# A change to a kernel

A Trainium2 kernel in Tile for eight cores. Each change is traced through the code before it is run; then its result is given, and at the end why.

## The inputs

From the reference program:

~~~python
kernel_name = 'mk_adaln_d1_jaxref_r8_272dc4'
~~~

The reference program's inputs, by name, type and shape, before any split over the cores:

~~~text
L0_attn_x: bfloat16 [8, 256, 256]
L0_attn_rms1_w: bfloat16 [256]
L0_attn_rms2_w: bfloat16 [256]
L0_attn_Wq: bfloat16 [256, 1536]
L0_attn_Wk: bfloat16 [256, 1536]
L0_attn_Wv: bfloat16 [256, 3072]
L0_attn_Wa: bfloat16 [256, 32]
L0_attn_Wb: bfloat16 [256, 32]
L0_attn_Wg: bfloat16 [256, 3072]
L0_attn_dt_bias: bfloat16 [32]
L0_attn_A_log: bfloat16 [32]
L0_attn_conv_q_w: bfloat16 [1536, 4]
L0_attn_conv_k_w: bfloat16 [1536, 4]
L0_attn_conv_v_w: bfloat16 [3072, 4]
L0_attn_gnorm_w: bfloat16 [96]
L0_attn_Wo: bfloat16 [3072, 256]
L0_attn_W1: bfloat16 [256, 704]
L0_attn_W3: bfloat16 [256, 704]
L0_attn_W2: bfloat16 [704, 256]
L0_ffn_gate_w: bfloat16 [256, 8]
L0_ffn_w1: bfloat16 [8, 256, 128]
L0_ffn_b1: bfloat16 [8, 128]
L0_ffn_w2: bfloat16 [8, 128, 256]
L0_ffn_b2: bfloat16 [8, 256]
L0_ffn_shared_w1: bfloat16 [256, 256]
L0_ffn_shared_b1: bfloat16 [256]
L0_ffn_shared_w2: bfloat16 [256, 256]
L0_ffn_shared_b2: bfloat16 [256]
L0_c: bfloat16 [8, 256]
L0_wmod: bfloat16 [256, 1536]
~~~

## The kernel

This version passes the check below. Parts that the changes do not touch are left out, as marked.

~~~python
from contextlib import ExitStack
from concourse import bass, mybir
F32 = mybir.dt.float32
BF = mybir.dt.bfloat16
I32 = mybir.dt.int32
AF = mybir.ActivationFunctionType
ALU = mybir.AluOpType
AX = mybir.AxisListType
CORES = ("core_a", "core_b", "hbm")
T, D = 256, 256
H, DK, DV = 32, 48, 96
NG, GH = 8, 4
INTER = 704
RMS_EPS = 1e-5
L2_EPS = 1e-6
LN_EPS = 1e-5
def input_shard_spec():
    return {
        "L0_attn_x": (CORES, None, None),
        "L0_c": (CORES, None),
    }
def kernel(tc, ins, outs):
    nc = tc.nc
    out = outs[0][:, :, :]
    ins = {k: v[tuple(slice(None) for _ in v.shape)] for k, v in ins.items()}
    es = ExitStack()
    with es:
        const = es.enter_context(tc.tile_pool(name="const", bufs=1))
        work = es.enter_context(tc.tile_pool(name="work", bufs=2))
        grp = es.enter_context(tc.tile_pool(name="grp", bufs=1))
        rot = es.enter_context(tc.tile_pool(name="rot", bufs=3))
        psum = es.enter_context(tc.tile_pool(name="psum", bufs=2, space=bass.MemoryType.PSUM))
        _body(tc, nc, ins, out, const, work, grp, rot, psum)
def _body(tc, nc, ins, out, const, work, grp, rot, psum):
    NOSYNC = mybir.DependencyInfo(mybir.DependencyClass.NoSync, mybir.DependencyReason.DATA)
    V, S, G, PE = nc.vector, nc.scalar, nc.gpsimd, nc.tensor
    class Bank:
        def __init__(self, shape, dtype=F32, tag="d", bufs=4):
            self.t = psum.tile(shape, dtype, name="ps_" + tag, tag=tag, bufs=bufs)
            self.last = None
        def mm(self, o, lhsT, rhs, start=True, stop=True):
            i = PE.matmul(o, lhsT=lhsT, rhs=rhs, start=start, stop=stop, skip_group_check=True)
            self._chain(i)
        def tr(self, o, in_, ident):
            self._chain(PE.transpose(o, in_, ident))
        def _chain(self, i):
            if self.last is not None:
                tc.add_manual_dep(i.ins, self.last, NOSYNC, reason="bank order")
            self.last = i.ins.name
    def rsqrt(x, n, tag):
        y = work.tile([128, n], F32, name=tag + "y", tag=f"rsy{n}")
        t = work.tile([128, n], F32, name=tag + "t", tag=f"rst{n}")
        V.tensor_scalar(y[:].bitcast(I32), x.bitcast(I32), -0.5, 1597463007.0, ALU.mult, ALU.add)
        for it in range(3):
            V.tensor_tensor(t[:], x, y[:], ALU.mult)
            V.scalar_tensor_tensor(t[:], t[:], -0.5, y[:], ALU.mult, ALU.mult)
            V.scalar_tensor_tensor(x if it == 2 else y[:], t[:], 1.5, y[:], ALU.add, ALU.mult)
    def bc(ap, shape):
        return ap.to_broadcast(shape)
    xt = const.tile([128, 2, 256], BF, name="xt")
    nc.sync.dma_start(out=xt[:], in_=ins["L0_attn_x"][0].rearrange("(a p) d -> p a d", p=128))
    ct = const.tile([128, 2], BF, name="ct")
    nc.sync.dma_start(out=ct[:], in_=ins["L0_c"][0].rearrange("(k p) -> p k", p=128))
    wmod = grp.tile([128, 2, 1536], BF, name="wmod", tag="wmod", bufs=1)
    wmod_d = ins["L0_wmod"].rearrange("(k p) n -> p k n", p=128)
    nc.sync.dma_start(out=wmod[:, :, 0:512], in_=wmod_d[:, :, 0:512])
    nc.sync.dma_start(out=wmod[:, :, 512:1536], in_=wmod_d[:, :, 512:1536])
    wab = const.tile([128, 2, 64], BF, name="wab")
    nc.sync.dma_start(out=wab[:, :, 0:32], in_=ins["L0_attn_Wa"].rearrange("(k p) n -> p k n", p=128))
    nc.sync.dma_start(out=wab[:, :, 32:64], in_=ins["L0_attn_Wb"].rearrange("(k p) n -> p k n", p=128))
    rms1 = const.tile([128, 2], BF, name="rms1")
    nc.sync.dma_start(out=rms1[:], in_=ins["L0_attn_rms1_w"].rearrange("(k p) -> p k", p=128))
    cwqk_in = const.tile([16, 2, 2, 192], BF, name="cwqk_in")
    nc.sync.dma_start(out=cwqk_in[:, 0], in_=ins["L0_attn_conv_k_w"].rearrange("(h r c) k -> h r (c k)", r=2, c=DK))
    nc.sync.dma_start(out=cwqk_in[:, 1], in_=ins["L0_attn_conv_q_w"].rearrange("(h r c) k -> h r (c k)", r=2, c=DK))
    cwv_in = const.tile([24, 512], BF, name="cwv_in")
    nc.sync.dma_start(out=cwv_in[:], in_=ins["L0_attn_conv_v_w"].rearrange("(i p) k -> i (p k)", p=128))
    dtb = const.tile([128, 32], BF, name="dtb")
    nc.sync.dma_start(out=dtb[:], in_=bc(ins["L0_attn_dt_bias"].unsqueeze(0), [128, 32]))
    alog = const.tile([128, 32], BF, name="alog")
    nc.sync.dma_start(out=alog[:], in_=bc(ins["L0_attn_A_log"].unsqueeze(0), [128, 32]))
# ... lines 82 to 85 left out
    def group_weights(g):
        wqk = grp.tile([128, 2, 2, 4, 2, 64], BF, name="wqk", bufs=2)
        st = grp.tile([128, 2, 2, 384], BF, name="wst", bufs=1)
        nc.sync.dma_start(out=st[:, 0], in_=wk_d[:, :, g * 384:(g + 1) * 384])
        nc.sync.dma_start(out=st[:, 1], in_=wq_d[:, :, g * 384:(g + 1) * 384])
        V.memset(wqk[:, :, :, :, :, 48:64], 0.0)
        for w in range(2):
            for k in range(2):
                V.tensor_copy(out=wqk[:, k, w, :, :, 0:48], in_=st[:, w, k].rearrange("p (h r c) -> p h r c", r=2, c=DK))
        wv = grp.tile([128, 2, 768], BF, name="wv", bufs=2)
        wg = grp.tile([128, 2, 768], BF, name="wg", bufs=2)
        nc.sync.dma_start(out=wv[:], in_=wv_d[:, :, g * 768:(g + 1) * 768])
        nc.sync.dma_start(out=wg[:], in_=wg_d[:, :, g * 768:(g + 1) * 768])
        return wqk, wv, wg
    gw = {0: group_weights(0), 1: group_weights(1)}
    wo = const.tile([128, 24, 256], BF, name="wo")
    wo_d = ins["L0_attn_Wo"].rearrange("(i p) n -> p i n", p=128)
    for i in range(2):
        nc.sync.dma_start(out=wo[:, i * 12:(i + 1) * 12], in_=wo_d[:, i * 12:(i + 1) * 12])
    gnw = const.tile([128, 3], BF, name="gnw")
    gn_d = ins["L0_attn_gnorm_w"].unsqueeze(1)
    for i, p0, p1, c0 in ((0, 0, 96, 0), (0, 96, 128, 0), (1, 0, 64, 32), (1, 64, 128, 0), (2, 0, 32, 64), (2, 32, 128, 0)):
        nc.sync.dma_start(out=gnw[p0:p1, i:i + 1], in_=gn_d[c0:c0 + p1 - p0])
    rms2 = const.tile([128, 2], BF, name="rms2")
    nc.sync.dma_start(out=rms2[:], in_=ins["L0_attn_rms2_w"].rearrange("(k p) -> p k", p=128))
    ones = const.tile([128, 128], BF, name="ones")
    V.memset(ones[:], 1.0)
    ident = const.tile([128, 128], BF, name="ident")
    G.affine_select(out=ident[:], in_=ones[:], pattern=[[1, 128]], compare_op=ALU.is_equal, fill=0.0, base=0, channel_multiplier=-1)
    triu = const.tile([128, 128], BF, name="triu")
    G.affine_select(out=triu[:], in_=ones[:], pattern=[[1, 128]], compare_op=ALU.is_ge, fill=0.0, base=0, channel_multiplier=-1)
    sfx = const.tile([128, 128], BF, name="sfx")
    G.affine_select(out=sfx[:], in_=ones[:], pattern=[[-1, 128]], compare_op=ALU.is_ge, fill=0.0, base=-1, channel_multiplier=1)
    blk1 = const.tile([128, 2], BF, name="blk1")
    V.memset(blk1[:], 0.0)
    V.memset(blk1[0:64, 0:1], 1.0)
    V.memset(blk1[64:128, 1:2], 1.0)
    neg = const.tile([128, 4, 128], BF, name="neg")
    V.memset(neg[:], 0.0)
    G.affine_select(out=neg[:], in_=neg[:], pattern=[[0, 4], [1, 128]], compare_op=ALU.is_ge, fill=-30000.0, base=0, channel_multiplier=-1)
    hsel = const.tile([4, 2, 128], BF, name="hsel")
    V.memset(hsel[:], 1.0)
    G.affine_select(out=hsel[:].rearrange("p a (r c) -> p (a r) c", r=2), in_=hsel[:].rearrange("p a (r c) -> p (a r) c", r=2),
                    pattern=[[1, 4], [0, 64]], compare_op=ALU.is_equal, fill=0.0, base=0, channel_multiplier=-1)
    wmask = const.tile([128, 7, 64], BF, name="wmask")
    V.memset(wmask[:], -1.0)
    for n in range(7):
        wm = wmask[:, n].rearrange("p (a b) -> p a b", b=1 << n)
        G.affine_select(out=wm, in_=wm, pattern=[[-(2 << n), 64 >> n], [0, 1 << n]], compare_op=ALU.is_ge, fill=0.0, base=-(1 << n), channel_multiplier=1)
        G.affine_select(out=wm, in_=wm, pattern=[[2 << n, 64 >> n], [0, 1 << n]], compare_op=ALU.is_ge, fill=0.0, base=(2 << n) - 1, channel_multiplier=-1)
    Wbuf = [[const.tile([128, 8, 128], BF, name=f"Wn{i}_{n}") for n in range(7)] for i in range(2)]
    for i in range(2):
        for n in range(7):
            G.memset(Wbuf[i][n][:].bitcast(F32), 0.0)
    dsel = const.tile([96, 32], BF, name="dsel")
    for i in range(3):
        G.affine_select(out=dsel[32 * i:32 * i + 32], in_=ones[32 * i:32 * i + 32, 0:32], pattern=[[1, 32]], compare_op=ALU.is_equal, fill=0.0, base=0, channel_multiplier=-1)
    dL = [const.tile([128, 128], BF, name=f"dL{c}") for c in range(2)]
    dR = [const.tile([128, 32, 128], BF, name=f"dR{c}", tag=f"dR{c}") for c in range(2)]
    for c in range(2):
        S.copy(out=dR[c][0:96], in_=bc(dsel[:].unsqueeze(2), [96, 32, 128]))
        V.memset(dL[c][96:128], 1.0)
    cps = Bank([128, 2, 4, 16], BF)
    cwqk = const.tile([128, 16, 2, 4], BF, name="cwqk")
    V.memset(cwqk[:], 0.0)
    for w in range(2):
        for r in range(2):
            v = cwqk_in[:, w, r].rearrange("h (c k) -> h c k", k=4)
            for k in range(4):
                cps.tr(cps.t[r * 64:r * 64 + 48, w, k], v[:, :, k], ident[0:16, 0:16])
    for r in range(2):
        V.tensor_copy(out=cwqk[r * 64:r * 64 + 48], in_=cps.t[r * 64:r * 64 + 48].rearrange("p w k h -> p h w k"))
    cps = Bank([128, 4, 24], BF)
    cwv = const.tile([128, 24, 4], BF, name="cwv")
    v = cwv_in[:].rearrange("i (c k) -> i c k", k=4)
    for k in range(4):
        cps.tr(cps.t[:, k], v[:, :, k], ident[0:24, 0:24])
    V.tensor_copy(out=cwv[:], in_=cps.t[:].rearrange("p k i -> p i k"))
    cth = work.tile([128, 2], F32, name="cth")
    S.activation(cth[:], ct[:], AF.Tanh, scale=0.5)
    V.tensor_scalar(cth[:], cth[:], 0.5, 0.5, ALU.mult, ALU.add)
    cs = work.tile([128, 2], F32, name="cs")
    V.tensor_tensor(cs[:], cth[:], ct[:], ALU.mult)
    csb = const.tile([128, 2, 128], BF, name="csb")
    V.tensor_copy(out=csb[:], in_=bc(cs[:].unsqueeze(2), [128, 2, 128]))
    mod = const.tile([128, 6, 256], F32, name="mod")
    def mod_part(i):
        b = Bank([128, 512])
        for k in range(2):
            b.mm(b.t[:], csb[:, k], wmod[:, k, i * 512:(i + 1) * 512], start=k == 0, stop=k == 1)
        V.tensor_copy(out=mod[:, 2 * i:2 * i + 2], in_=b.t[:].rearrange("p (a d) -> p a d", a=2))
    def one_plus(i):
        V.tensor_scalar(mod[:, i], mod[:, i], 1.0, None, ALU.add)
    def clamp(i):
        both = work.tile([128, 2, 256], F32, name="clamp", tag="h2", bufs=1)
        a, s = both[:, 0], both[:, 1]
        V.scalar_tensor_tensor(a, mod[:, i], -1.0, mod[:, i], ALU.mult, ALU.max)
        V.tensor_scalar(a, a, 0.25, None, ALU.max)
        V.tensor_scalar(s, mod[:, i], 0.0, 2.0, ALU.is_ge, ALU.mult)
        V.tensor_scalar(s, s, -1.0, None, ALU.add)
        V.tensor_tensor(mod[:, i], a, s, ALU.mult)
    mod_part(0)
    one_plus(1)
    def ln_stats(src, tagp):
        st = work.tile([128, 6], F32, name=tagp + "st")
        V.bn_stats(out=st[:], in_=src)
        mv = work.tile([128, 2], F32, name=tagp + "mv")
        V.bn_aggr(out=mv[:], in_=st[:])
        return mv
    def layernorm_mod(dst, src, scale_i, shift_i, tagp):
        mv = ln_stats(src, tagp)
        rs = work.tile([128, 1], F32, name=tagp + "rs")
        V.tensor_scalar(rs[:], mv[:, 1:2], LN_EPS, None, ALU.add)
        rsqrt(rs[:], 1, tagp)
        V.tensor_scalar(dst, src, mv[:, 0:1], rs[:], ALU.subtract, ALU.mult)
        V.tensor_tensor(dst, dst, mod[:, scale_i], ALU.mult)
        V.tensor_tensor(dst, dst, mod[:, shift_i], ALU.add)
    def rms_scale(src, tagp):
        mv = ln_stats(src, tagp)
        ms = work.tile([128, 1], F32, name=tagp + "ms")
        V.tensor_tensor(ms[:], mv[:, 0:1], mv[:, 0:1], ALU.mult)
        V.tensor_tensor(ms[:], ms[:], mv[:, 1:2], ALU.add)
        V.tensor_scalar(ms[:], ms[:], RMS_EPS, None, ALU.add)
        rsqrt(ms[:], 1, tagp)
        return ms
    def transposed(dst, src, wcol):
        for k in range(2):
            b = Bank([128, 256], BF)
            for c in range(2):
                b.tr(b.t[:, c * 128:(c + 1) * 128], src[:, c, k * 128:(k + 1) * 128], ident[:])
            if wcol is None:
                V.tensor_copy(out=dst[:, k], in_=b.t[:])
            else:
                V.tensor_scalar(dst[:, k], b.t[:], wcol[:, k:k + 1], None, ALU.mult)
    h = const.tile([128, 2, 256], F32, name="h", tag="h")
    hr = work.tile([128, 2, 256], BF, name="hr", tag="ff", bufs=1)
    for c in range(2):
        layernorm_mod(h[:, c], xt[:, c], 1, 0, "ln1")
        ms = rms_scale(h[:, c], "r1")
        V.tensor_scalar(hr[:, c], h[:, c], ms[:], None, ALU.mult)
    hT = const.tile([128, 2, 256], BF, name="hT")
    rms1f = const.tile([128, 2], F32, name="rms1f")
    V.tensor_copy(out=rms1f[:], in_=rms1[:])
    rms2f = const.tile([128, 2], F32, name="rms2f")
    V.tensor_copy(out=rms2f[:], in_=rms2[:])
    transposed(hT, hr, rms1f)
    bab = Bank([128, 2, 64])
    for c in range(2):
        for k in range(2):
            bab.mm(bab.t[:, c], hT[:, k, c * 128:(c + 1) * 128], wab[:, k], start=k == 0, stop=k == 1)
    sp = work.tile([128, 2, 32], F32, name="sp")
    V.tensor_tensor(sp[:], bab.t[:, :, 0:32], bc(dtb[:].unsqueeze(1), [128, 2, 32]), ALU.add)
    beta = const.tile([128, 2, 32], F32, name="beta")
    S.activation(beta[:], bab.t[:, :, 32:64], AF.Tanh, scale=0.5)
    V.tensor_scalar(beta[:], beta[:], 0.5, 0.5, ALU.mult, ALU.add)
    S.activation(sp[:], sp[:], AF.Softplus)
    ea = work.tile([128, 32], F32, name="ea")
    S.activation(ea[:], alog[:], AF.Exp)
    gg = work.tile([128, 2, 32], F32, name="gg")
    V.tensor_tensor(gg[:], sp[:], bc(ea[:].unsqueeze(1), [128, 2, 32]), ALU.mult)
    V.tensor_scalar(gg[:], gg[:], -1.0, -88.0, ALU.mult, ALU.max)
    gp = const.tile([128, 2, 3, 32], BF, name="gp")
    gres = work.tile([128, 2, 32], F32, name="gres")
    V.tensor_copy(out=gp[:, :, 0], in_=gg[:])
    V.tensor_tensor(gres[:], gg[:], gp[:, :, 0], ALU.subtract)
    V.tensor_copy(out=gp[:, :, 1], in_=gres[:])
    V.tensor_tensor(gres[:], gres[:], gp[:, :, 1], ALU.subtract)
    V.tensor_copy(out=gp[:, :, 2], in_=gres[:])
    E = const.tile([128, 32, 2, 128], BF, name="E", tag="E")
# ... lines 255 to 259 left out
    ecum = const.tile([128, 2, 32], F32, name="ecum")
    S.activation(ecum[:], bcum.t[:], AF.Exp)
    for c in range(2):
        bG = Bank([96, 128])
        g3 = work.tile([128, 3, 3, 32], BF, name="g3")
        V.tensor_copy(out=g3[:], in_=bc(gp[:, c].unsqueeze(2), [128, 3, 3, 32]))
        for i in range(3):
            bG.mm(bG.t[:], g3[:, i].rearrange("p a h -> p (a h)"), triu[:], start=i == 0, stop=i == 2)
        par = work.tile([96, 128], BF, name="gpart", bufs=1)
        r1 = work.tile([96, 128], F32, name="gr1", bufs=1)
        V.tensor_copy(out=par[:], in_=bG.t[:])
        V.tensor_tensor(r1[:], bG.t[:], par[:], ALU.subtract)
        mid = work.tile([96, 128], BF, name="gmid", bufs=1)
        V.tensor_copy(out=mid[:], in_=r1[:])
        V.tensor_copy(out=par[32:64], in_=mid[32:64])
        V.tensor_tensor(r1[64:96], r1[64:96], mid[64:96], ALU.subtract)
        V.tensor_copy(out=par[64:96], in_=r1[64:96])
# ... lines 277 to 279 left out
    for g in range(NG):
        for c in range(2):
            for h0 in (g * GH,):
                b = Bank([128, 4, 128])
                b.mm(b.t[:], dL[c][0:99], dR[c][0:99, h0:h0 + 4], start=True, stop=False)
                b.mm(b.t[:], ident[:], neg[:], start=False, stop=True)
                S.activation(E[:, h0:h0 + 4, c], b.t[:], AF.Exp)
    w13 = const.tile([128, 2, 2, INTER], BF, name="w13", tag="dR0")
    nc.sync.dma_start(out=w13[:, 0], in_=ins["L0_attn_W1"].rearrange("(k p) n -> p k n", p=128))
    nc.sync.dma_start(out=w13[:, 1], in_=ins["L0_attn_W3"].rearrange("(k p) n -> p k n", p=128))
    gwt = const.tile([128, 2, 8], BF, name="gwt")
    nc.sync.dma_start(out=gwt[:], in_=ins["L0_ffn_gate_w"].rearrange("(k p) n -> p k n", p=128))
    late1 = const.tile([128, 4096], BF, name="late1", tag="dR1")
# ... lines 293 to 299 left out
    b1in = const.tile([10, 128], BF, name="b1in")
    nc.sync.dma_start(out=b1in[0:8], in_=ins["L0_ffn_b1"][:, :])
    nc.sync.dma_start(out=b1in[8:10], in_=ins["L0_ffn_shared_b1"].rearrange("(e n) -> e n", n=128))
    b2 = const.tile([8, 256], BF, name="b2")
    nc.sync.dma_start(out=b2[:], in_=ins["L0_ffn_b2"][:, :])
    sb2 = const.tile([1, 256], BF, name="sb2")
    nc.sync.dma_start(out=sb2[:], in_=ins["L0_ffn_shared_b2"].unsqueeze(0))
    gnf = const.tile([128, 3], F32, name="gnf")
    V.tensor_copy(out=gnf[:], in_=gnw[:])
    wov = wo[:].rearrange("p (a i) n -> p a i n", i=3)
    for i in range(3):
        V.tensor_scalar(wov[:, :, i], wov[:, :, i], gnf[:, i:i + 1], None, ALU.mult)
    NPB = 4
    pbuf = [const.tile([128, 2, 259], BF, name=f"pbuf{i}") for i in range(NPB)]
    for p in pbuf:
        V.memset(p[:, :, 0:3], 0.0)
    pcnt = [0]
    def next_p():
        pcnt[0] += 1
        return pbuf[pcnt[0] % NPB]
    oacc = const.tile([128, 2, 256], F32, name="oacc")
    st = [dict() for _ in range(NG)]
    def conv(g):
        me = st[g]
        if g % 2 == 0:
            me["w"] = gw.pop(g // 2)
            if g // 2 + 2 < NG // 2:
                gw[g // 2 + 2] = group_weights(g // 2 + 2)
        else:
            me["w"] = st[g - 1]["w"]
        wqk, wv, wg = me["w"]
        kq = me["kq"] = grp.tile([128, 2, 8, 128], BF, name="kq", tag="kq", bufs=3)
        bss = Bank([128, 2, 4, 2], tag="s", bufs=1)
        for hl in range(2):
            hp = g * 2 + hl
            wl = (g % 2) * 2 + hl
            dg = rot.tile([128, 8, 128], BF, name="dgqk", tag="dgqk", bufs=2)
# ... lines 337 to 349 left out
            sq = rot.tile([128, 4, 128], BF, name="sq", bufs=2)
# ... lines 351 to 354 left out
        vt = me["vt"] = grp.tile([128, 2, 384], BF, name="vt", bufs=3)
        gt = me["gt"] = grp.tile([128, 2, 384], BF, name="gt", bufs=3)
        o0 = (g % 2) * 384
        ps, dvs = [], []
        for j in range(3):
            dv = rot.tile([128, 4, 128], BF, name="dgv", tag="dgv", bufs=4)
# ... lines 361 to 372 left out
        hs = slice(g * GH, (g + 1) * GH)
        rk = grp.tile([128, 2, 2, 2], F32, name="rk", bufs=2)
        V.tensor_scalar(rk[:], bss.t[:, :, 0:2].rearrange("p h c r -> p c h r"), L2_EPS, None, ALU.add)
        epsq = me["epsq"] = grp.tile([128, 2, 4], F32, name="epsq", bufs=3)
        V.tensor_scalar(epsq[:].rearrange("p c (h r) -> p c h r", r=2), bss.t[:, :, 2:4].rearrange("p h c r -> p c h r"),
                        L2_EPS, float(DK) * RMS_EPS, ALU.add, ALU.mult)
        rsqrt(rk[:].rearrange("p c h r -> p (c h r)"), 8, "rk")
        rkf = rk[:].rearrange("p c h r -> p c (h r)")
        brk = grp.tile([128, 2, 4], F32, name="brk", bufs=2)
        V.tensor_tensor(brk[:], beta[:, :, hs], rkf, ALU.mult)
        st2 = grp.tile([128, 4, 4], BF, name="st2", bufs=2)
        V.tensor_tensor(st2[:, 0:2], brk[:], rkf, ALU.mult)
        V.tensor_tensor(st2[:, 2], st2[:, 1], ecum[:, 1, hs], ALU.mult)
        V.tensor_copy(out=st2[:, 3], in_=ecum[:, 1, hs])
# ... lines 387 to 398 left out
        st2T = grp.tile([4, 4, 128], BF, name="st2T", bufs=2)
        V.tensor_copy(out=st2T[:], in_=bst.t[:])
# ... lines 401 to 411 left out
        yield
    def delta(g):
        me = st[g]
        kq, vt, gt, epsq = me["kq"], me["vt"], me["gt"], me["epsq"]
        hs = slice(g * GH, (g + 1) * GH)
        X = grp.tile([128, 8, 128], BF, name="X", bufs=2)
        Y = grp.tile([128, 8, 128], BF, name="Y", bufs=2)
        idv = ident[:].rearrange("p (a w) -> p a w", w=2)
        id0, id1 = (bc(idv[:, :, w].unsqueeze(1), [128, 8, 64]) for w in range(2))
        G.tensor_copy(out=X[:, :, 1::2], in_=id1)
        G.tensor_copy(out=Y[:, :, 0::2], in_=id0)
        BP = grp.tile([128, GH, 2, 2, 128], BF, name="BP", tag="BP", bufs=2)
# ... lines 424 to 431 left out
        for n in range(7):
            bsz = 1 << n
            nb = 64 // bsz
            Wn = Wbuf[g % 2][n]
            def half(t, which, q=slice(None)):
                return t.rearrange("p q (a w b) -> p q a w b", w=2, b=bsz)[:, q, :, which]
            def flat(t, q=slice(None)):
                return t[:, q].rearrange("p q (a b) -> p q a b", b=bsz)
            b = Bank([128, 8, 64])
# ... lines 441 to 450 left out
            if n == 0:
                V.tensor_tensor(X[:, :, 0::2], Wn[:, :, 0::2], id0, ALU.add)
            elif n < 6:
                bx = Bank([128, 8, 64])
                bx.mm(flat(bx.t[:]), ident[:], half(X[:], 0), start=True, stop=False)
                for q in range(8):
                    bx.mm(bx.t[:, q].rearrange("p (a b) -> p a b", b=bsz), Y[:, q], half(Wn[:], 0, q), start=False, stop=True)
            by = Bank([128, 8, 64])
            by.mm(flat(by.t[:]), ident[:], id1.unsqueeze(3) if n == 0 else half(Y[:], 1), start=True, stop=False)
            for q in range(8):
                rhs = idv[:, :, 1].unsqueeze(2) if n == 0 else half(Y[:], 1, q)
                by.mm(by.t[:, q].rearrange("p (a b) -> p a b", b=bsz), Wn[:, q], rhs, start=False, stop=True)
            if bx is not None:
                S.copy(out=half(X[:], 0), in_=flat(bx.t[:]))
            if n % 2 == 0:
                V.tensor_copy(out=half(Y[:], 1), in_=flat(by.t[:]))
            else:
                S.copy(out=half(Y[:], 1), in_=flat(by.t[:]))
            yield
        dl = grp.tile([128, 2, 4, DV], BF, name="dl", bufs=2)
# ... lines 471 to 473 left out
        S.copy(out=dl[:, 0], in_=b.t[:])
# ... lines 475 to 477 left out
        kt = grp.tile([128, 4, 64], BF, name="kt", bufs=2)
        V.tensor_tensor(kt[:], bk.t[:].rearrange("p h (r c) -> p (h r) c", c=64), bc(ecum[:, 0, hs].unsqueeze(2), [128, 4, 64]), ALU.mult)
        S1 = grp.tile([128, 2, 2, DV], BF, name="S1", bufs=2)
# ... lines 481 to 485 left out
        V.tensor_copy(out=S1[0:64, :, 0], in_=b.t[0:64, :, 0:DV])
        S.copy(out=S1[64:128, :, 1], in_=b.t[64:128, :, DV:2 * DV])
        yield
        rhs1 = grp.tile([128, 384], BF, name="rhs1", bufs=2)
# ... lines 490 to 497 left out
        S.copy(out=dl[:, 1], in_=b.t[:])
        yield
        og = grp.tile([128, 2, 384], BF, name="og", bufs=2)
        oss = work.tile([128, 2, 4], F32, name="oss")
        for c in range(2):
# ... lines 503 to 507 left out
            osq = work.tile([128, 4, DV], BF, name="osq")
# ... lines 509 to 511 left out
        yield
        V.scalar_tensor_tensor(oss[:], oss[:], 1.0 / DV, epsq[:], ALU.mult, ALU.add)
        rsqrt(oss[:].rearrange("p c h -> p (c h)"), 8, "o")
        for c in range(2):
            ogv = og[:, c].rearrange("p (h v) -> p h v", v=DV)
            G.tensor_tensor(ogv, ogv, bc(oss[:, c].unsqueeze(2), [128, 4, DV]), ALU.mult)
        yield
        b = Bank([128, 3, 2, 128], BF)
# ... lines 520 to 522 left out
        ogT = me["ogT"] = grp.tile([128, 3, 2, 128], BF, name="ogT", bufs=3)
        S.copy(out=ogT[:], in_=b.t[:])
# ... lines 525 to 531 left out
        yield
    def late_mod():
        mod_part(1)
        yield
        mod_part(2)
        yield
        one_plus(4)
        clamp(2)
        clamp(5)
        yield
    for _ in conv(0):
# ... lines 543 to 562 left out
    we2 = grp.tile([128, 10, 256], BF, name="we2", tag="wmod", bufs=1)
    nc.sync.dma_start(out=we2[:, 0:8], in_=ins["L0_ffn_w2"].rearrange("e p n -> p e n"))
    nc.sync.dma_start(out=we2[:, 8:10], in_=ins["L0_ffn_shared_w2"].rearrange("(e p) n -> p e n", p=128))
    ff = work.tile([128, 2, 256], BF, name="ff", tag="ff", bufs=1)
    for c in range(2):
        ms = rms_scale(oacc[:, c], "r2")
        V.tensor_scalar(ff[:, c], oacc[:, c], ms[:], None, ALU.mult)
    ffT = const.tile([128, 2, 256], BF, name="ffT")
    transposed(ffT, ff, rms2f)
    tail = const.tile([128, 8192], BF, name="tail", tag="E")
    hid = tail[:, 6656:8192].rearrange("p (i t) -> p i t", i=6)
    he = tail[:, 4096:6656].rearrange("p (e t) -> p e t", e=10)
    every = tail[:, 0:4096].rearrange("p (r f) -> p r f", r=8)
    for i in range(6):
# ... lines 577 to 581 left out
        sl = work.tile([128, 256], BF, name="sl")
# ... lines 583 to 589 left out
    x1 = const.tile([128, 2, 256], F32, name="x1", tag="h")
# ... lines 591 to 593 left out
    h2 = work.tile([128, 2, 256], F32, name="h2", tag="h2", bufs=1)
    h2b = work.tile([128, 2, 256], BF, name="h2b", bufs=1)
    for c in range(2):
        layernorm_mod(h2[:, c], x1[:, c], 4, 3, "ln2")
    V.tensor_copy(out=h2b[:], in_=h2[:])
    h2T = const.tile([128, 2, 256], BF, name="h2T")
    transposed(h2T, h2b, None)
# ... lines 601 to 604 left out
    lg = work.tile([128, 2, 8], F32, name="lg")
    V.tensor_copy(out=lg[:], in_=bl.t[:])
    gates = work.tile([128, 2, 8], BF, name="gates")
    for c in range(2):
        top = work.tile([128, 8], F32, name="top")
        V.max(out=top[:], in_=lg[:, c])
        th = work.tile([128, 1], F32, name="th")
        V.tensor_tensor(th[:], top[:, 0:1], top[:, 1:2], ALU.subtract)
        S.activation(th[:], th[:], AF.Tanh, scale=0.5)
        p2 = work.tile([128, 1], F32, name="p2")
        V.tensor_scalar(p2[:], th[:], -0.5, 0.5, ALU.mult, ALU.add)
        ga = work.tile([128, 8], F32, name="ga")
# ... lines 617 to 622 left out
    gT = work.tile([8, 2, 128], BF, name="gT")
    V.tensor_copy(out=gT[:], in_=bt.t[:])
    bb1 = Bank([128, 10], BF)
    bb1.tr(bb1.t[:], b1in[:], ident[0:10, 0:10])
    b1t = const.tile([128, 10], F32, name="b1t")
    V.tensor_copy(out=b1t[:], in_=bb1.t[:])
# ... lines 629 to 647 left out
    res = work.tile([128, 2, 256], F32, name="res", tag="h2", bufs=1)
    V.tensor_tensor(res[:], b.t[:], bc(mod[:, 5].unsqueeze(1), [128, 2, 256]), ALU.mult)
    mine = const.tile([128, 512], BF, name="mine")
# ... lines 651 to 657 left out
~~~

## The check

Each version is built for the chip and then run in the instruction-level simulator with its race detector on. The run must end, and the outputs must be finite and agree with the reference within bounds. A version can fail by a data race, a semaphore race, a deadlock, NaN or inf, wrong values, a read of memory that it has not written, or a refusal by the build. The simulator fills memory that was never written with NaN and refuses most reads of bytes that still belong to an earlier tile. Tile gives a tile its slot at its first write; tiles of one tag take their slots in the order in which the code first writes them, while other ready work may be reordered; a deadlock over slots is found when the kernel is built.

## Change 1, to the kernel above

~~~diff
--- before.py
+++ after.py
@@ -47,38 +47,45 @@
             if self.last is not None:
                 tc.add_manual_dep(i.ins, self.last, NOSYNC, reason="bank order")
             self.last = i.ins.name
-    def rsqrt(x, n, tag):
-        y = work.tile([128, n], F32, name=tag + "y", tag=f"rsy{n}")
-        t = work.tile([128, n], F32, name=tag + "t", tag=f"rst{n}")
-        V.tensor_scalar(y[:].bitcast(I32), x.bitcast(I32), -0.5, 1597463007.0, ALU.mult, ALU.add)
+    def rsqrt(x, n, tag, e=None):
+        e = e or V
+        y = work.tile([128, n], F32, name=tag + "y", tag=f"rsy{n}{tag}")
+        t = work.tile([128, n], F32, name=tag + "t", tag=f"rst{n}{tag}")
+        e.tensor_scalar(y[:].bitcast(I32), x.bitcast(I32), -0.5, 1597463007.0, ALU.mult, ALU.add)
         for it in range(3):
-            V.tensor_tensor(t[:], x, y[:], ALU.mult)
-            V.scalar_tensor_tensor(t[:], t[:], -0.5, y[:], ALU.mult, ALU.mult)
-            V.scalar_tensor_tensor(x if it == 2 else y[:], t[:], 1.5, y[:], ALU.add, ALU.mult)
+            if e is V:
+                e.tensor_tensor(t[:], x, y[:], ALU.mult)
+                e.scalar_tensor_tensor(t[:], t[:], -0.5, y[:], ALU.mult, ALU.mult)
+                e.scalar_tensor_tensor(x if it == 2 else y[:], t[:], 1.5, y[:], ALU.add, ALU.mult)
+            else:
+                e.tensor_tensor(t[:], x, y[:], ALU.mult)
+                e.tensor_tensor(t[:], t[:], y[:], ALU.mult)
+                e.tensor_scalar(t[:], t[:], -0.5, 1.5, ALU.mult, ALU.add)
+                e.tensor_tensor(x if it == 2 else y[:], t[:], y[:], ALU.mult)
     def bc(ap, shape):
         return ap.to_broadcast(shape)
     xt = const.tile([128, 2, 256], BF, name="xt")
-    nc.sync.dma_start(out=xt[:], in_=ins["L0_attn_x"][0].rearrange("(a p) d -> p a d", p=128))
-    ct = const.tile([128, 2], BF, name="ct")
-    nc.sync.dma_start(out=ct[:], in_=ins["L0_c"][0].rearrange("(k p) -> p k", p=128))
+    xt_d = ins["L0_attn_x"][0].rearrange("(a p) d -> p a d", p=128)
     wmod = grp.tile([128, 2, 1536], BF, name="wmod", tag="wmod", bufs=1)
     wmod_d = ins["L0_wmod"].rearrange("(k p) n -> p k n", p=128)
+    ct = const.tile([128, 2], BF, name="ct")
+    nc.scalar.dma_start(out=ct[:], in_=ins["L0_c"][0].rearrange("(k p) -> p k", p=128))
+    nc.sync.dma_start(out=xt[:], in_=xt_d)
     nc.sync.dma_start(out=wmod[:, :, 0:512], in_=wmod_d[:, :, 0:512])
-    nc.sync.dma_start(out=wmod[:, :, 512:1536], in_=wmod_d[:, :, 512:1536])
+    cwqk_in = const.tile([16, 2, 2, 192], BF, name="cwqk_in")
+    nc.scalar.dma_start(out=cwqk_in[:, 0], in_=ins["L0_attn_conv_k_w"].rearrange("(h r c) k -> h r (c k)", r=2, c=DK))
+    nc.scalar.dma_start(out=cwqk_in[:, 1], in_=ins["L0_attn_conv_q_w"].rearrange("(h r c) k -> h r (c k)", r=2, c=DK))
+    cwv_in = const.tile([24, 512], BF, name="cwv_in")
+    nc.scalar.dma_start(out=cwv_in[:], in_=ins["L0_attn_conv_v_w"].rearrange("(i p) k -> i (p k)", p=128))
     wab = const.tile([128, 2, 64], BF, name="wab")
-    nc.sync.dma_start(out=wab[:, :, 0:32], in_=ins["L0_attn_Wa"].rearrange("(k p) n -> p k n", p=128))
-    nc.sync.dma_start(out=wab[:, :, 32:64], in_=ins["L0_attn_Wb"].rearrange("(k p) n -> p k n", p=128))
+    nc.scalar.dma_start(out=wab[:, :, 0:32], in_=ins["L0_attn_Wa"].rearrange("(k p) n -> p k n", p=128))
+    nc.scalar.dma_start(out=wab[:, :, 32:64], in_=ins["L0_attn_Wb"].rearrange("(k p) n -> p k n", p=128))
     rms1 = const.tile([128, 2], BF, name="rms1")
     nc.sync.dma_start(out=rms1[:], in_=ins["L0_attn_rms1_w"].rearrange("(k p) -> p k", p=128))
-    cwqk_in = const.tile([16, 2, 2, 192], BF, name="cwqk_in")
-    nc.sync.dma_start(out=cwqk_in[:, 0], in_=ins["L0_attn_conv_k_w"].rearrange("(h r c) k -> h r (c k)", r=2, c=DK))
-    nc.sync.dma_start(out=cwqk_in[:, 1], in_=ins["L0_attn_conv_q_w"].rearrange("(h r c) k -> h r (c k)", r=2, c=DK))
-    cwv_in = const.tile([24, 512], BF, name="cwv_in")
-    nc.sync.dma_start(out=cwv_in[:], in_=ins["L0_attn_conv_v_w"].rearrange("(i p) k -> i (p k)", p=128))
+    alog = const.tile([128, 32], BF, name="alog")
+    nc.sync.dma_start(out=alog[:], in_=bc(ins["L0_attn_A_log"].unsqueeze(0), [128, 32]))
     dtb = const.tile([128, 32], BF, name="dtb")
     nc.sync.dma_start(out=dtb[:], in_=bc(ins["L0_attn_dt_bias"].unsqueeze(0), [128, 32]))
-    alog = const.tile([128, 32], BF, name="alog")
-    nc.sync.dma_start(out=alog[:], in_=bc(ins["L0_attn_A_log"].unsqueeze(0), [128, 32]))
     wk_d = ins["L0_attn_Wk"].rearrange("(k p) n -> p k n", p=128)
     wq_d = ins["L0_attn_Wq"].rearrange("(k p) n -> p k n", p=128)
     wv_d = ins["L0_attn_Wv"].rearrange("(k p) n -> p k n", p=128)
@@ -97,70 +104,15 @@
         nc.sync.dma_start(out=wv[:], in_=wv_d[:, :, g * 768:(g + 1) * 768])
         nc.sync.dma_start(out=wg[:], in_=wg_d[:, :, g * 768:(g + 1) * 768])
         return wqk, wv, wg
-    gw = {0: group_weights(0), 1: group_weights(1)}
-    wo = const.tile([128, 24, 256], BF, name="wo")
-    wo_d = ins["L0_attn_Wo"].rearrange("(i p) n -> p i n", p=128)
-    for i in range(2):
-        nc.sync.dma_start(out=wo[:, i * 12:(i + 1) * 12], in_=wo_d[:, i * 12:(i + 1) * 12])
-    gnw = const.tile([128, 3], BF, name="gnw")
-    gn_d = ins["L0_attn_gnorm_w"].unsqueeze(1)
-    for i, p0, p1, c0 in ((0, 0, 96, 0), (0, 96, 128, 0), (1, 0, 64, 32), (1, 64, 128, 0), (2, 0, 32, 64), (2, 32, 128, 0)):
-        nc.sync.dma_start(out=gnw[p0:p1, i:i + 1], in_=gn_d[c0:c0 + p1 - p0])
-    rms2 = const.tile([128, 2], BF, name="rms2")
-    nc.sync.dma_start(out=rms2[:], in_=ins["L0_attn_rms2_w"].rearrange("(k p) -> p k", p=128))
     ones = const.tile([128, 128], BF, name="ones")
     V.memset(ones[:], 1.0)
     ident = const.tile([128, 128], BF, name="ident")
     G.affine_select(out=ident[:], in_=ones[:], pattern=[[1, 128]], compare_op=ALU.is_equal, fill=0.0, base=0, channel_multiplier=-1)
-    triu = const.tile([128, 128], BF, name="triu")
-    G.affine_select(out=triu[:], in_=ones[:], pattern=[[1, 128]], compare_op=ALU.is_ge, fill=0.0, base=0, channel_multiplier=-1)
-    sfx = const.tile([128, 128], BF, name="sfx")
-    G.affine_select(out=sfx[:], in_=ones[:], pattern=[[-1, 128]], compare_op=ALU.is_ge, fill=0.0, base=-1, channel_multiplier=1)
-    blk1 = const.tile([128, 2], BF, name="blk1")
-    V.memset(blk1[:], 0.0)
-    V.memset(blk1[0:64, 0:1], 1.0)
-    V.memset(blk1[64:128, 1:2], 1.0)
-    neg = const.tile([128, 4, 128], BF, name="neg")
-    V.memset(neg[:], 0.0)
-    G.affine_select(out=neg[:], in_=neg[:], pattern=[[0, 4], [1, 128]], compare_op=ALU.is_ge, fill=-30000.0, base=0, channel_multiplier=-1)
-    hsel = const.tile([4, 2, 128], BF, name="hsel")
-    V.memset(hsel[:], 1.0)
-    G.affine_select(out=hsel[:].rearrange("p a (r c) -> p (a r) c", r=2), in_=hsel[:].rearrange("p a (r c) -> p (a r) c", r=2),
-                    pattern=[[1, 4], [0, 64]], compare_op=ALU.is_equal, fill=0.0, base=0, channel_multiplier=-1)
-    wmask = const.tile([128, 7, 64], BF, name="wmask")
-    V.memset(wmask[:], -1.0)
-    for n in range(7):
-        wm = wmask[:, n].rearrange("p (a b) -> p a b", b=1 << n)
-        G.affine_select(out=wm, in_=wm, pattern=[[-(2 << n), 64 >> n], [0, 1 << n]], compare_op=ALU.is_ge, fill=0.0, base=-(1 << n), channel_multiplier=1)
-        G.affine_select(out=wm, in_=wm, pattern=[[2 << n, 64 >> n], [0, 1 << n]], compare_op=ALU.is_ge, fill=0.0, base=(2 << n) - 1, channel_multiplier=-1)
-    Wbuf = [[const.tile([128, 8, 128], BF, name=f"Wn{i}_{n}") for n in range(7)] for i in range(2)]
-    for i in range(2):
-        for n in range(7):
-            G.memset(Wbuf[i][n][:].bitcast(F32), 0.0)
     dsel = const.tile([96, 32], BF, name="dsel")
     for i in range(3):
         G.affine_select(out=dsel[32 * i:32 * i + 32], in_=ones[32 * i:32 * i + 32, 0:32], pattern=[[1, 32]], compare_op=ALU.is_equal, fill=0.0, base=0, channel_multiplier=-1)
     dL = [const.tile([128, 128], BF, name=f"dL{c}") for c in range(2)]
     dR = [const.tile([128, 32, 128], BF, name=f"dR{c}", tag=f"dR{c}") for c in range(2)]
-    for c in range(2):
-        S.copy(out=dR[c][0:96], in_=bc(dsel[:].unsqueeze(2), [96, 32, 128]))
-        V.memset(dL[c][96:128], 1.0)
-    cps = Bank([128, 2, 4, 16], BF)
-    cwqk = const.tile([128, 16, 2, 4], BF, name="cwqk")
-    V.memset(cwqk[:], 0.0)
-    for w in range(2):
-        for r in range(2):
-            v = cwqk_in[:, w, r].rearrange("h (c k) -> h c k", k=4)
-            for k in range(4):
-                cps.tr(cps.t[r * 64:r * 64 + 48, w, k], v[:, :, k], ident[0:16, 0:16])
-    for r in range(2):
-        V.tensor_copy(out=cwqk[r * 64:r * 64 + 48], in_=cps.t[r * 64:r * 64 + 48].rearrange("p w k h -> p h w k"))
-    cps = Bank([128, 4, 24], BF)
-    cwv = const.tile([128, 24, 4], BF, name="cwv")
-    v = cwv_in[:].rearrange("i (c k) -> i c k", k=4)
-    for k in range(4):
-        cps.tr(cps.t[:, k], v[:, :, k], ident[0:24, 0:24])
-    V.tensor_copy(out=cwv[:], in_=cps.t[:].rearrange("p k i -> p i k"))
     cth = work.tile([128, 2], F32, name="cth")
     S.activation(cth[:], ct[:], AF.Tanh, scale=0.5)
     V.tensor_scalar(cth[:], cth[:], 0.5, 0.5, ALU.mult, ALU.add)
@@ -169,6 +121,8 @@
     csb = const.tile([128, 2, 128], BF, name="csb")
     V.tensor_copy(out=csb[:], in_=bc(cs[:].unsqueeze(2), [128, 2, 128]))
     mod = const.tile([128, 6, 256], F32, name="mod")
+    ea = work.tile([128, 32], F32, name="ea")
+    S.activation(ea[:], alog[:], AF.Exp)
     def mod_part(i):
         b = Bank([128, 512])
         for k in range(2):
@@ -186,28 +140,8 @@
         V.tensor_tensor(mod[:, i], a, s, ALU.mult)
     mod_part(0)
     one_plus(1)
-    def ln_stats(src, tagp):
-        st = work.tile([128, 6], F32, name=tagp + "st")
-        V.bn_stats(out=st[:], in_=src)
-        mv = work.tile([128, 2], F32, name=tagp + "mv")
-        V.bn_aggr(out=mv[:], in_=st[:])
-        return mv
-    def layernorm_mod(dst, src, scale_i, shift_i, tagp):
-        mv = ln_stats(src, tagp)
-        rs = work.tile([128, 1], F32, name=tagp + "rs")
-        V.tensor_scalar(rs[:], mv[:, 1:2], LN_EPS, None, ALU.add)
-        rsqrt(rs[:], 1, tagp)
-        V.tensor_scalar(dst, src, mv[:, 0:1], rs[:], ALU.subtract, ALU.mult)
-        V.tensor_tensor(dst, dst, mod[:, scale_i], ALU.mult)
-        V.tensor_tensor(dst, dst, mod[:, shift_i], ALU.add)
-    def rms_scale(src, tagp):
-        mv = ln_stats(src, tagp)
-        ms = work.tile([128, 1], F32, name=tagp + "ms")
-        V.tensor_tensor(ms[:], mv[:, 0:1], mv[:, 0:1], ALU.mult)
-        V.tensor_tensor(ms[:], ms[:], mv[:, 1:2], ALU.add)
-        V.tensor_scalar(ms[:], ms[:], RMS_EPS, None, ALU.add)
-        rsqrt(ms[:], 1, tagp)
-        return ms
+    for c in range(2):
+        S.copy(out=dR[c][0:96], in_=bc(dsel[:].unsqueeze(2), [96, 32, 128]))
     def transposed(dst, src, wcol):
         for k in range(2):
             b = Bank([128, 256], BF)
@@ -219,28 +153,95 @@
                 V.tensor_scalar(dst[:, k], b.t[:], wcol[:, k:k + 1], None, ALU.mult)
     h = const.tile([128, 2, 256], F32, name="h", tag="h")
     hr = work.tile([128, 2, 256], BF, name="hr", tag="ff", bufs=1)
-    for c in range(2):
-        layernorm_mod(h[:, c], xt[:, c], 1, 0, "ln1")
-        ms = rms_scale(h[:, c], "r1")
-        V.tensor_scalar(hr[:, c], h[:, c], ms[:], None, ALU.mult)
+    def stats2(src, tagp):
+        st = work.tile([128, 2, 6], F32, name=tagp + "st", tag="lnst")
+        mv = work.tile([128, 2, 2], F32, name=tagp + "mv", tag="lnmv")
+        for c in range(2):
+            V.bn_stats(out=st[:, c], in_=src[:, c])
+            V.bn_aggr(out=mv[:, c], in_=st[:, c])
+        return mv
+    def layernorm_mod(dst, src, scale_i, shift_i, tagp):
+        mv = stats2(src, tagp)
+        rs = work.tile([128, 2], F32, name=tagp + "rs", tag="lnrs")
+        V.tensor_scalar(rs[:], mv[:, :, 1], LN_EPS, None, ALU.add)
+        rsqrt(rs[:], 2, "")
+        for c in range(2):
+            V.tensor_scalar(dst[:, c], src[:, c], mv[:, c, 0:1], rs[:, c:c + 1], ALU.subtract, ALU.mult)
+            V.tensor_tensor(dst[:, c], dst[:, c], mod[:, scale_i], ALU.mult)
+            V.tensor_tensor(dst[:, c], dst[:, c], mod[:, shift_i], ALU.add)
+    def rms_scaled(dst, src, tagp):
+        mv = stats2(src, tagp)
+        ms = work.tile([128, 2], F32, name=tagp + "ms", tag="lnrs")
+        V.tensor_tensor(ms[:], mv[:, :, 0], mv[:, :, 0], ALU.mult)
+        V.scalar_tensor_tensor(ms[:], ms[:], RMS_EPS, mv[:, :, 1], ALU.add, ALU.add)
+        rsqrt(ms[:], 2, "")
+        for c in range(2):
+            V.tensor_scalar(dst[:, c], src[:, c], ms[:, c:c + 1], None, ALU.mult)
+    layernorm_mod(h, xt, 1, 0, "ln1")
+    rms_scaled(hr, h, "r1")
     hT = const.tile([128, 2, 256], BF, name="hT")
     rms1f = const.tile([128, 2], F32, name="rms1f")
     V.tensor_copy(out=rms1f[:], in_=rms1[:])
-    rms2f = const.tile([128, 2], F32, name="rms2f")
-    V.tensor_copy(out=rms2f[:], in_=rms2[:])
     transposed(hT, hr, rms1f)
+    triu = const.tile([128, 128], BF, name="triu")
+    G.affine_select(out=triu[:], in_=ones[:], pattern=[[1, 128]], compare_op=ALU.is_ge, fill=0.0, base=0, channel_multiplier=-1)
+    sfx = const.tile([128, 128], BF, name="sfx")
+    G.affine_select(out=sfx[:], in_=ones[:], pattern=[[-1, 128]], compare_op=ALU.is_ge, fill=0.0, base=-1, channel_multiplier=1)
+    blk1 = const.tile([128, 2], BF, name="blk1")
+    V.memset(blk1[:], 0.0)
+    V.memset(blk1[0:64, 0:1], 1.0)
+    V.memset(blk1[64:128, 1:2], 1.0)
+    neg = const.tile([128, 4, 128], BF, name="neg")
+    V.memset(neg[:], 0.0)
+    G.affine_select(out=neg[:], in_=neg[:], pattern=[[0, 4], [1, 128]], compare_op=ALU.is_ge, fill=-30000.0, base=0, channel_multiplier=-1)
+    for c in range(2):
+        V.memset(dL[c][96:128], 1.0)
+    gw = {0: group_weights(0)}
+    cps = Bank([128, 2, 4, 16], BF)
+    cwqk = const.tile([128, 16, 2, 4], BF, name="cwqk")
+    V.memset(cwqk[:], 0.0)
+    for w in range(2):
+        for r in range(2):
+            v = cwqk_in[:, w, r].rearrange("h (c k) -> h c k", k=4)
+            for k in range(4):
+                cps.tr(cps.t[r * 64:r * 64 + 48, w, k], v[:, :, k], ident[0:16, 0:16])
+    for r in range(2):
+        V.tensor_copy(out=cwqk[r * 64:r * 64 + 48], in_=cps.t[r * 64:r * 64 + 48].rearrange("p w k h -> p h w k"))
+    cps = Bank([128, 4, 24], BF)
+    cwv = const.tile([128, 24, 4], BF, name="cwv")
+    v = cwv_in[:].rearrange("i (c k) -> i c k", k=4)
+    for k in range(4):
+        cps.tr(cps.t[:, k], v[:, :, k], ident[0:24, 0:24])
+    V.tensor_copy(out=cwv[:], in_=cps.t[:].rearrange("p k i -> p i k"))
+    hsel = const.tile([4, 2, 128], BF, name="hsel")
+    V.memset(hsel[:], 1.0)
+    G.affine_select(out=hsel[:].rearrange("p a (r c) -> p (a r) c", r=2), in_=hsel[:].rearrange("p a (r c) -> p (a r) c", r=2),
+                    pattern=[[1, 4], [0, 64]], compare_op=ALU.is_equal, fill=0.0, base=0, channel_multiplier=-1)
+    wmask = const.tile([128, 5, 64], BF, name="wmask")
+    V.memset(wmask[:], -1.0)
+    for n in range(5):
+        wm = wmask[:, n].rearrange("p (a b) -> p a b", b=1 << n)
+        G.affine_select(out=wm, in_=wm, pattern=[[-(2 << n), 64 >> n], [0, 1 << n]], compare_op=ALU.is_ge, fill=0.0, base=-(1 << n), channel_multiplier=1)
+        G.affine_select(out=wm, in_=wm, pattern=[[2 << n, 64 >> n], [0, 1 << n]], compare_op=ALU.is_ge, fill=0.0, base=(2 << n) - 1, channel_multiplier=-1)
+    Wbuf = [[const.tile([128, 8, 128], BF, name=f"Wn{i}_{n}") for n in range(7)] for i in range(2)]
+    for n in range(7):
+        (G if n % 2 else V).memset(Wbuf[0][n][:].bitcast(F32), 0.0)
+    for n in range(7):
+        G.memset(Wbuf[1][n][:].bitcast(F32), 0.0)
+    NPB = 4
+    pbuf = [const.tile([128, 2, 259], BF, name=f"pbuf{i}") for i in range(NPB)]
+    for p in pbuf:
+        V.memset(p[:, :, 0:3], 0.0)
     bab = Bank([128, 2, 64])
     for c in range(2):
         for k in range(2):
             bab.mm(bab.t[:, c], hT[:, k, c * 128:(c + 1) * 128], wab[:, k], start=k == 0, stop=k == 1)
     sp = work.tile([128, 2, 32], F32, name="sp")
     V.tensor_tensor(sp[:], bab.t[:, :, 0:32], bc(dtb[:].unsqueeze(1), [128, 2, 32]), ALU.add)
+    S.activation(sp[:], sp[:], AF.Softplus)
     beta = const.tile([128, 2, 32], F32, name="beta")
     S.activation(beta[:], bab.t[:, :, 32:64], AF.Tanh, scale=0.5)
     V.tensor_scalar(beta[:], beta[:], 0.5, 0.5, ALU.mult, ALU.add)
-    S.activation(sp[:], sp[:], AF.Softplus)
-    ea = work.tile([128, 32], F32, name="ea")
-    S.activation(ea[:], alog[:], AF.Exp)
     gg = work.tile([128, 2, 32], F32, name="gg")
     V.tensor_tensor(gg[:], sp[:], bc(ea[:].unsqueeze(1), [128, 2, 32]), ALU.mult)
     V.tensor_scalar(gg[:], gg[:], -1.0, -88.0, ALU.mult, ALU.max)
@@ -284,6 +285,20 @@
                 b.mm(b.t[:], dL[c][0:99], dR[c][0:99, h0:h0 + 4], start=True, stop=False)
                 b.mm(b.t[:], ident[:], neg[:], start=False, stop=True)
                 S.activation(E[:, h0:h0 + 4, c], b.t[:], AF.Exp)
+    gw[1] = group_weights(1)
+    nc.sync.dma_start(out=wmod[:, :, 512:1536], in_=wmod_d[:, :, 512:1536])
+    wo = const.tile([128, 24, 256], BF, name="wo")
+    wo_d = ins["L0_attn_Wo"].rearrange("(i p) n -> p i n", p=128)
+    for i in range(2):
+        nc.sync.dma_start(out=wo[:, i * 12:(i + 1) * 12], in_=wo_d[:, i * 12:(i + 1) * 12])
+    gnw = const.tile([128, 3], BF, name="gnw")
+    gn_d = ins["L0_attn_gnorm_w"].unsqueeze(1)
+    for i, p0, p1, c0 in ((0, 0, 96, 0), (0, 96, 128, 0), (1, 0, 64, 32), (1, 64, 128, 0), (2, 0, 32, 64), (2, 32, 128, 0)):
+        nc.sync.dma_start(out=gnw[p0:p1, i:i + 1], in_=gn_d[c0:c0 + p1 - p0])
+    rms2 = const.tile([128, 2], BF, name="rms2")
+    nc.sync.dma_start(out=rms2[:], in_=ins["L0_attn_rms2_w"].rearrange("(k p) -> p k", p=128))
+    rms2f = const.tile([128, 2], F32, name="rms2f")
+    V.tensor_copy(out=rms2f[:], in_=rms2[:])
     w13 = const.tile([128, 2, 2, INTER], BF, name="w13", tag="dR0")
     nc.sync.dma_start(out=w13[:, 0], in_=ins["L0_attn_W1"].rearrange("(k p) n -> p k n", p=128))
     nc.sync.dma_start(out=w13[:, 1], in_=ins["L0_attn_W3"].rearrange("(k p) n -> p k n", p=128))
@@ -309,10 +324,6 @@
     wov = wo[:].rearrange("p (a i) n -> p a i n", i=3)
     for i in range(3):
         V.tensor_scalar(wov[:, :, i], wov[:, :, i], gnf[:, i:i + 1], None, ALU.mult)
-    NPB = 4
-    pbuf = [const.tile([128, 2, 259], BF, name=f"pbuf{i}") for i in range(NPB)]
-    for p in pbuf:
-        V.memset(p[:, :, 0:3], 0.0)
     pcnt = [0]
     def next_p():
         pcnt[0] += 1
@@ -323,8 +334,6 @@
         me = st[g]
         if g % 2 == 0:
             me["w"] = gw.pop(g // 2)
-            if g // 2 + 2 < NG // 2:
-                gw[g // 2 + 2] = group_weights(g // 2 + 2)
         else:
             me["w"] = st[g - 1]["w"]
         wqk, wv, wg = me["w"]
@@ -376,14 +385,14 @@
         epsq = me["epsq"] = grp.tile([128, 2, 4], F32, name="epsq", bufs=3)
         V.tensor_scalar(epsq[:].rearrange("p c (h r) -> p c h r", r=2), bss.t[:, :, 2:4].rearrange("p h c r -> p c h r"),
                         L2_EPS, float(DK) * RMS_EPS, ALU.add, ALU.mult)
-        rsqrt(rk[:].rearrange("p c h r -> p (c h r)"), 8, "rk")
+        rsqrt(rk[:].rearrange("p c h r -> p (c h r)"), 8, "rk", G)
         rkf = rk[:].rearrange("p c h r -> p c (h r)")
         brk = grp.tile([128, 2, 4], F32, name="brk", bufs=2)
-        V.tensor_tensor(brk[:], beta[:, :, hs], rkf, ALU.mult)
+        G.tensor_tensor(brk[:], beta[:, :, hs], rkf, ALU.mult)
         st2 = grp.tile([128, 4, 4], BF, name="st2", bufs=2)
-        V.tensor_tensor(st2[:, 0:2], brk[:], rkf, ALU.mult)
-        V.tensor_tensor(st2[:, 2], st2[:, 1], ecum[:, 1, hs], ALU.mult)
-        V.tensor_copy(out=st2[:, 3], in_=ecum[:, 1, hs])
+        G.tensor_tensor(st2[:, 0:2], brk[:], rkf, ALU.mult)
+        G.tensor_tensor(st2[:, 2], st2[:, 1], ecum[:, 1, hs], ALU.mult)
+        G.tensor_copy(out=st2[:, 3], in_=ecum[:, 1, hs])
         for c in range(2):
             cb = Bank([128, 384], tag="pc", bufs=3)
             for j in range(3):
@@ -409,6 +418,8 @@
             for k in range(2):
                 b.mm(b.t[:], hT[:, k, c * 128:(c + 1) * 128], wg[:, k, o0:o0 + 384], start=k == 0, stop=k == 1)
             S.activation(gt[:, c], b.t[:], AF.Silu)
+        if g % 2 == 1 and g // 2 + 2 < NG // 2:
+            gw[g // 2 + 2] = group_weights(g // 2 + 2)
         yield
     def delta(g):
         me = st[g]
@@ -452,20 +463,31 @@
                 V.tensor_tensor(X[:, :, 0::2], Wn[:, :, 0::2], id0, ALU.add)
             elif n < 6:
                 bx = Bank([128, 8, 64])
-                bx.mm(flat(bx.t[:]), ident[:], half(X[:], 0), start=True, stop=False)
+                if n < 5:
+                    bx.mm(flat(bx.t[:]), ident[:], half(X[:], 0), start=True, stop=False)
                 for q in range(8):
-                    bx.mm(bx.t[:, q].rearrange("p (a b) -> p a b", b=bsz), Y[:, q], half(Wn[:], 0, q), start=False, stop=True)
+                    bx.mm(bx.t[:, q].rearrange("p (a b) -> p a b", b=bsz), Y[:, q], half(Wn[:], 0, q), start=n == 5, stop=True)
             by = Bank([128, 8, 64])
-            by.mm(flat(by.t[:]), ident[:], id1.unsqueeze(3) if n == 0 else half(Y[:], 1), start=True, stop=False)
+            if n in (1, 3):
+                by.mm(flat(by.t[:]), ident[:], half(Y[:], 1), start=True, stop=False)
             for q in range(8):
                 rhs = idv[:, :, 1].unsqueeze(2) if n == 0 else half(Y[:], 1, q)
-                by.mm(by.t[:, q].rearrange("p (a b) -> p a b", b=bsz), Wn[:, q], rhs, start=False, stop=True)
-            if bx is not None:
-                S.copy(out=half(X[:], 0), in_=flat(bx.t[:]))
-            if n % 2 == 0:
-                V.tensor_copy(out=half(Y[:], 1), in_=flat(by.t[:]))
+                by.mm(by.t[:, q].rearrange("p (a b) -> p a b", b=bsz), Wn[:, q], rhs, start=n not in (1, 3), stop=True)
+            if n < 5:
+                if bx is not None:
+                    S.copy(out=half(X[:], 0), in_=flat(bx.t[:]))
+                if n == 0:
+                    V.tensor_tensor(Y[:, :, 1::2], by.t[:], id1, ALU.add)
+                elif n % 2 == 0:
+                    V.tensor_tensor(half(Y[:], 1), flat(by.t[:]), half(Y[:], 1), ALU.add)
+                else:
+                    S.copy(out=half(Y[:], 1), in_=flat(by.t[:]))
             else:
-                S.copy(out=half(Y[:], 1), in_=flat(by.t[:]))
+                for a in range(nb):
+                    r1, r2 = slice(2 * a * bsz, (2 * a + 1) * bsz), slice((2 * a + 1) * bsz, (2 * a + 2) * bsz)
+                    if bx is not None:
+                        S.copy(out=half(X[:], 0)[r2, :, a], in_=flat(bx.t[:])[r2, :, a])
+                    V.tensor_copy(out=half(Y[:], 1)[r1, :, a], in_=flat(by.t[:])[r1, :, a])
             yield
         dl = grp.tile([128, 2, 4, DV], BF, name="dl", bufs=2)
         b = Bank([128, 4, DV])
@@ -511,7 +533,7 @@
             V.tensor_tensor(og[:, c], b.t[:].rearrange("p q v -> p (q v)"), gt[:, c], ALU.mult)
         yield
         V.scalar_tensor_tensor(oss[:], oss[:], 1.0 / DV, epsq[:], ALU.mult, ALU.add)
-        rsqrt(oss[:].rearrange("p c h -> p (c h)"), 8, "o")
+        rsqrt(oss[:].rearrange("p c h -> p (c h)"), 8, "o", G)
         for c in range(2):
             ogv = og[:, c].rearrange("p (h v) -> p h v", v=DV)
             G.tensor_tensor(ogv, ogv, bc(oss[:, c].unsqueeze(2), [128, 4, DV]), ALU.mult)
@@ -564,9 +586,7 @@
     nc.sync.dma_start(out=we2[:, 0:8], in_=ins["L0_ffn_w2"].rearrange("e p n -> p e n"))
     nc.sync.dma_start(out=we2[:, 8:10], in_=ins["L0_ffn_shared_w2"].rearrange("(e p) n -> p e n", p=128))
     ff = work.tile([128, 2, 256], BF, name="ff", tag="ff", bufs=1)
-    for c in range(2):
-        ms = rms_scale(oacc[:, c], "r2")
-        V.tensor_scalar(ff[:, c], oacc[:, c], ms[:], None, ALU.mult)
+    rms_scaled(ff, oacc, "r2")
     ffT = const.tile([128, 2, 256], BF, name="ffT")
     transposed(ffT, ff, rms2f)
     tail = const.tile([128, 8192], BF, name="tail", tag="E")
@@ -593,8 +613,7 @@
     V.tensor_tensor(x1[:], x1[:], xt[:], ALU.add)
     h2 = work.tile([128, 2, 256], F32, name="h2", tag="h2", bufs=1)
     h2b = work.tile([128, 2, 256], BF, name="h2b", bufs=1)
-    for c in range(2):
-        layernorm_mod(h2[:, c], x1[:, c], 4, 3, "ln2")
+    layernorm_mod(h2, x1, 4, 3, "ln2")
     V.tensor_copy(out=h2b[:], in_=h2[:])
     h2T = const.tile([128, 2, 256], BF, name="h2T")
     transposed(h2T, h2b, None)
~~~

### Trace

1. Hunks in order.
 - `rsqrt` gains an engine argument `e`, a four-op variant, and tags `rsy{n}{tag}` and `rst{n}{tag}`.
 - Input DMAs are reordered; `ct`, `cwqk_in`, `cwv_in` and `wab` go to the scalar queue. The `wmod[:, :, 512:1536]` load, `wo`, `gnw`, `rms2`, `rms2f` and `gw[1]` move after the E loop.
 - Constants, the `cwqk`/`cwv` transposes, `wmask` (7 to 5 planes) and the `Wbuf` memsets move after `transposed(hT, ...)`; `pbuf` and `ea` move up.
 - `stats2`, `layernorm_mod` and `rms_scaled` handle both row chunks, with tags `lnst`, `lnmv`, `lnrs`.
 - `conv`: the `rk`, `brk`, `st2` chain moves to GpSimd, and the prefetch to the end of odd groups.
 - `delta`: identity matmuls are dropped at some n, and block copies are used at n = 5, 6. The final `rsqrt` runs on GpSimd.

2. `rsqrt` on GpSimd. Old: t = x·y, t = t·(−0.5)·y, y = (t + 1.5)·y. New: t = x·y, t = t·y, t = −0.5t + 1.5, y = t·y. These are equal, and trip `it == 2` writes `x`. Can GpSimd reach the operands? `rk`, `oss`, `y` and `t` are SBUF tiles. `brk`, `st2`, `beta` and `ecum` are SBUF too. The PSUM reads of `bss.t` remain on `V.tensor_scalar`, for `rk` and `epsq`. The Trainium skill says GpSimd cannot touch PSUM, and no moved operand is there. The seed op on int32 views is a `tensor_scalar`, and the skill gives ordinary GpSimd elementwise work as fp32; its exact-integer exception is a same-dtype `tensor_tensor` add. The seed is therefore computed as on VectorE, up to rounding that three Newton steps absorb.

3. Slots of `rsqrt`. The tags are now `rsy2`, `rsy8rk` and `rsy8o`, two buffers each. `rk` and `o` no longer share slots between interleaved generators, so reuse is looser than before. Tile orders the cross-engine handoffs.

4. Statistics. `st` is [128, 2, 6] and `mv` is [128, 2, 2]; for c = 0 and 1, `bn_aggr` fills `mv[:, c]`. `mv[:, :, 1]` is the [128, 2] variance, and `rs[:, c:c + 1]` is a [128, 1] scalar. RMS takes (mean² + eps) + var, as before. Four calls pass through the two-buffer tags; each tile's last reader stands inside its own call, so no later slot waits on a future read. Callers now pass whole tiles: `h`, `xt`, `hr`, `oacc`, `ff`, `x1`, `h2`. Removing the per-call tags reduces space.

5. Moved constants. `dsel` needs `ones`, written earlier. `dR[c][0:96]` is copied after `mod_part(0)`, and `dL[c][96:128]` is memset before the `bG` loop. Both precede the E matmuls, which read rows 0:99. `triu` and `sfx` precede the cumulative sums; `neg` precedes E. `alog` is loaded before `ea`. `rms2f` is written before `transposed(ffT, ff, rms2f)`, and `gnf` still follows `gnw`. `cwqk_in` and `cwv_in` precede their transposes. No printed read lost its writer.

6. `wmod` second half. Does it land before `mod_part(1)`? That call is inside `late_mod`, traced after the new DMA, and Tile tracks the write of columns 512 to 1535. `mod_part(0)` reads only 0 to 511. `we2`, on the same tag, is first written after those generators, so slot order is kept.

7. Weight prefetch. `gw[0]` and `gw[1]` take both slots of `wqk`, `wv`, `wg`. At g = 1 the last statement before the yield loads `gw[2]`, after group 1's printed matmuls on `wg`. At g = 2 `gw.pop(1)` succeeds; at g = 3 `gw[3]` is loaded; at g = 4 `gw.pop(2)` succeeds; at g = 5, 4 < 4 is false; at g = 6 `gw.pop(3)` succeeds. The third allocation waits only on readers already traced, safer than before. `wst` has one buffer and its copies precede the next load.

8. `delta`, n = 0. `by` is [128, 8, 64] F32, 2 KiB, one bank. For q = 0..7 each matmul has start=True and its own 64 columns. The skill says `first_mm` clears bits of the whole bank but not data; nothing accumulates afterwards, so the columns survive. Then `Y[:, :, 1::2]` = `by` + `id1`, the same sum as the old identity matmul. One PSUM operand and one SBUF operand are legal on VectorE.

9. n = 1, 3: the identity matmul starts, then q runs with start=False, and ScalarE copies. n = 2, 4: every q has start=True, and VectorE adds the old half in place at identical addresses. `bx` for n = 1..4 still begins with the identity; for n = 5 each q starts alone.

10. n = 5: bsz = 32, nb = 2. a = 0 gives r1 = 0:32, r2 = 32:64; a = 1 gives 64:96 and 96:128. W lies in rows r2 and columns r1. WᵀY in the second half therefore lands in rows r1, where Y was zero before; rows r2 keep their diagonal inverse. For `bx`, Yᵀ times W lands in rows r2, where X was zero. So overwriting those blocks equals the old addition. Y's remaining rows were written at n = 0 and by the `id0` copy. n = 6: nb = 1, r1 = 0:64, r2 = 64:128. Partition starts are 0, 32, 64, 96. `bx` and `by` are different banks, so ScalarE and VectorE do not collide.

11. `wmask` with 5 planes. Is plane 5 or 6 still read? The reader is in the left-out lines of `delta`, which the diff does not touch; those ten lines cannot be settled here. The left-out lines of `conv` are likewise unseen. The printed lines show no index above 4.

12. `Wbuf[0]` memsets alternate between GpSimd and VectorE; each tile is fully zeroed as 32-bit words before `delta(0)`, and `Wbuf[1]` stays on GpSimd. `pbuf` pads are written before `conv`.

13. Weighing. No printed fault was met. The riskiest new access is the partial copy at n = 5 and 6, closed by W being confined to rows r2 and columns r1; the residual doubt is the unseen `wmask` reader, which would be out of bounds if it indexes 5. The forecast is a pass.

Verdict before the run: it passes the check (chance of passing: 82 in 100).

### Result

The version passed the check.

## Why change 1 passed

A near version read memory that it had not written, or went out of bounds:

~~~text
concourse.bass_interp.WorkerFailure: Worker process crashed during simulation: 1 (exit code 1), 2 (exit code 1), 3 (exit code 1), 4 (exit code 1), 5 (exit code 1), 6 (exit code 1), 7 (exit code 1), 8 (exit code 1)
Worker 1 raised RuntimeError: Attempt to read data for sbuf tensor wmod_110 (id: 7) accessed memory that's uninitialized
(The other workers' errors are in this exception's `raised`, and on stderr.)
~~~

From that version to this one:

~~~diff
--- before.py
+++ after.py
@@ -287,4 +287,5 @@
                 S.activation(E[:, h0:h0 + 4, c], b.t[:], AF.Exp)
     gw[1] = group_weights(1)
+    nc.sync.dma_start(out=wmod[:, :, 512:1536], in_=wmod_d[:, :, 512:1536])
     wo = const.tile([128, 24, 256], BF, name="wo")
     wo_d = ins["L0_attn_Wo"].rearrange("(i p) n -> p i n", p=128)
~~~

The change moves the second of the two `wmod` loads. Columns 0:512 still load at the top; the old line for `wmod[:, :, 512:1536]` is deleted there and stands again after `gw[1] = group_weights(1)`.

The readers are `b.mm(b.t[:], csb[:, k], wmod[:, k, i * 512:(i + 1) * 512], ...)`. `mod_part(0)` reads 0:512, which the first DMA wrote. `mod_part(1)` reads 512:1024 and `mod_part(2)` reads 1024:1536; both are called only in `late_mod`, defined after the moved DMA. Tile therefore sees the write before those reads and makes them wait for it.

The near version lacks exactly that one DMA line. Nothing else printed writes columns 512:1536 of that tile, and its run stopped with `sbuf tensor wmod_110` "accessed memory that's uninitialized". The message does not name the instruction; likely it is the first matmul of `mod_part(1)`. The deciding rule is the check's, shown by the message: the bytes of a tile that a matmul reads must be written before they are read. Before the change, the load at the top protected the same reads.

On a chip. No chip run of this version is shown, and a pass in the simulator leaves that open.

The trace in hindsight. Step 6 decided it: it names the writer of columns 512 to 1535 and places it before `late_mod`.

One phrase of step 4 is false: "(mean² + eps) + var, as before". The old `rms_scale` added the variance first and `RMS_EPS` last, so the order of the additions changed; the sum is the same up to rounding, and the forecast does not turn on it.

Step 11 rested on left-out lines: the `wmask` reader is not printed. The pass settles, in the simulator, that no unseen read of it failed the check, and that the block copies of step 10 give values within bounds.

To carry over. When a change splits or moves a load, list each column range of the tile with its readers, including those inside generators defined later, and confirm that a DMA writes each range before the first read is traced.
